# A change to a kernel

A Trainium2 kernel in raw Bass. Each change is traced through the code before it is run; then its result is given, and at the end why.

## The inputs

The reference program's inputs, by name, type and shape:

~~~text
L0_attn_x: float32 [2, 2048, 256]
L0_attn_W1_q: float32 [512, 64]
L0_attn_W2_q: float32 [512, 64]
L0_attn_W1_k: float32 [256, 64]
L0_attn_W2_k: float32 [256, 64]
L0_attn_W_v: float32 [256, 256]
L0_attn_b_v: float32 [256]
L0_attn_W_o: float32 [256, 256]
L0_attn_b_o: float32 [256]
L0_ffn_gate_w: float32 [16, 256]
L0_ffn_gate_b: float32 [16]
L0_ffn_We1: float32 [16, 256, 128]
L0_ffn_be1: float32 [16, 128]
L0_ffn_We2: float32 [16, 128, 256]
L0_ffn_be2: float32 [16, 256]
L0_ffn_We3: float32 [16, 256, 128]
L0_ffn_be3: float32 [16, 128]
L0_ffn_ws1: float32 [256, 256]
L0_ffn_bs1: float32 [256]
L0_ffn_ws2: float32 [256, 256]
L0_ffn_bs2: float32 [256]
L0_ffn_ws3: float32 [256, 256]
L0_ffn_bs3: float32 [256]
~~~

## The kernel

This version passes the check below. Parts that the changes do not touch are left out, as marked.

~~~python
from collections import namedtuple
from contextlib import ExitStack
import concourse.bass as bass
from concourse import mybir
FP32 = mybir.dt.float32
FP16 = mybir.dt.float16
BF16 = mybir.dt.bfloat16
I32 = mybir.dt.int32
ALU = mybir.AluOpType
ACT = mybir.ActivationFunctionType
AX = mybir.AxisListType.X
P = 128
BATCH, T, D = 2, 2048, 256
DC = D // P
TILES = BATCH * T // P
BT = 4
BLOCKS = TILES // BT
BW = BT * P
EPS = 1e-5
E, G, TOPK, INTER = 16, 4, 2, 128
SHARED = 2 * INTER
ROUND = 4
SLOT_TILES = -(-((TOPK * TILES * P + E * (P - 1)) // P) // ROUND) * ROUND
TO_WHOLE = 1.5 * 2.0 ** 23
LOWEST = -3.0e38
H, PL = 16, 6
DH = D // H
HG = 4
GROUPS = H // HG
HR = P // HG
QW = 512
QC = T // QW
KT = T // P
SCALE = 6.0 ** -0.5
def dma_rows(ap):
    return ap.rearrange("(n p) d -> p n d", p=P)
def over_partitions(ap, n, *shape):
    flat = ap.rearrange("(o n) -> o n", o=1) if len(ap.shape) == 1 else ap.rearrange("(o e) i -> o e i", o=1)
    return flat.to_broadcast([n, *shape])
class Core:
    pass
def setup(nc, core, x_dram, ctx):
    sb = lambda name, shape, dt=FP32: ctx.enter_context(nc.sbuf_tensor(name, shape, dt))
    core.x = sb("x_res", [P, TILES, D])
    core.ident = sb("ident", [P, P])
    core.ident16 = sb("ident16", [P, P], FP16)
    core.before = sb("before", [P, P], BF16)
    core.ones = sb("ones", [P, P], BF16)
    core.falling = sb("falling", [P, E])
    core.lower4 = sb("lower4", [P, G, G])
    core.full_tiles = sb("full_tiles", [P, TILES])
    core.tile_id = sb("tile_id", [P, SLOT_TILES])
    core.row_id = sb("row_id", [P, P])
    core.part_id = sb("part_id", [P, 1])
    core.tile_of_pair = sb("tile_of_pair", [P, TILES * TOPK])
    core.banks = ctx.enter_context(nc.psum_tensor("banks", [P, 8, 512], FP32))
    core.bank = [core.banks[:, i, :] for i in range(8)]
    x_loaded = ring_semaphores(nc, "x_loaded", BLOCKS)
    with nc.Block() as block:
        filled = nc.alloc_semaphore(name="filled")
        @block.sync
        def _(sp):
            rows = dma_rows(x_dram.rearrange("b t d -> (b t) d"))
            for b in range(BLOCKS):
                sp.dma_start(core.x[:, b * BT:(b + 1) * BT, :], rows[:, b * BT:(b + 1) * BT, :]).then_inc(x_loaded[b], 16)
        @block.gpsimd
        def _(pool):
            pool.memset(core.ident[:], 0.0)
            pool.memset(core.ident16[:], 0.0)
            pool.memset(core.before[:], 1.0)
            pool.memset(core.ones[:], 1.0)
            pool.memset(core.lower4[:], 1.0).then_inc(filled, 1)
            pool.iota(core.falling[:], [[-1, E]], base=E, channel_multiplier=0, allow_small_or_imprecise_dtypes=True)
            pool.iota(core.full_tiles[:], [[P, TILES]], base=0, channel_multiplier=0, allow_small_or_imprecise_dtypes=True)
            pool.iota(core.row_id[:], [[1, P]], base=0, channel_multiplier=0, allow_small_or_imprecise_dtypes=True)
            pool.iota(core.part_id[:], [[0, 1]], base=0, channel_multiplier=1, allow_small_or_imprecise_dtypes=True)
            pool.iota(core.tile_of_pair[:], [[1, TILES], [0, TOPK]], base=0, channel_multiplier=0, allow_small_or_imprecise_dtypes=True)
            pool.iota(core.tile_id[:], [[1, SLOT_TILES]], base=0, channel_multiplier=0, allow_small_or_imprecise_dtypes=True)
            pool.wait_ge(filled, 1)
            for eye in (core.ident, core.ident16):
                pool.affine_select(out=eye[:], in_=eye[:], compare_op=ALU.not_equal, fill=1.0, base=0,
                                   pattern=[[-1, P]], channel_multiplier=1)
            pool.affine_select(out=core.before[:], in_=core.before[:], compare_op=ALU.is_gt, fill=0.0, base=0,
                               pattern=[[1, P]], channel_multiplier=-1)
            pool.affine_select(out=core.lower4[:], in_=core.lower4[:], compare_op=ALU.is_gt, fill=0.0, base=0,
                               pattern=[[1, G], [-1, G]], channel_multiplier=0)
    return x_loaded
def norm_statistics(nc, dve, act, core, s, sem, x_loaded=None):
    if dve is not None:
        n = [0]
        def step(ins):
            n[0] += 1
            ins.then_inc(sem.stat_step, 1)
            dve.wait_ge(sem.stat_step, n[0])
        def block_statistics(i):
            for j in range(BT):
                dve.bn_stats(s.parts[:, bass.ds(i * BT + j, 1), :], core.x[:, bass.ds(i * BT + j, 1), :]
                             .rearrange("p o d -> p (o d)")).then_inc(sem.stats, 1)
# ... lines 99 to 120 left out
def semaphores(nc, tag, names):
    names = names.split()
    return namedtuple("Semaphores", names)(*[nc.alloc_semaphore(name=f"{tag}_{name}") for name in names])
def ring_semaphores(nc, name, n):
    return [nc.alloc_semaphore(name=f"{name}{k}") for k in range(n)]
def give_back(nc, *kinds):
    nc.clear_and_free_semaphores([one for kind in kinds for one in kind])
    nc.all_engine_barrier()
def block_steps(eng, emit, lag):
    for n in range(4):
        emit(n, n % 2, n // 2)
    with eng.Fori(2, BLOCKS // 2) as i:
        for q in range(2):
            emit(i * 2 + q, q, i)
    for n in range(BLOCKS, BLOCKS + lag):
        emit(n, n % 2, n // 2)
def has_block(n, lag):
    return not isinstance(n, int) or 0 <= n - lag < BLOCKS
def after(n, first):
    return not isinstance(n, int) or n >= first
def ffn(nc, core, w, xn_rows, y_slots, tag, x_loaded=None, out=None):
    ctx = ExitStack()
    with ctx:
        sb = lambda name, shape, dt=FP32: ctx.enter_context(nc.sbuf_tensor(f"{tag}_{name}", shape, dt))
        x, bank = core.x, core.bank
# ... lines 146 to 149 left out
        UP = DC * 2 * INTER + 2
# ... lines 151 to 157 left out
        PAIRS = TILES * TOPK
# ... lines 159 to 168 left out
        def ring(n, width):
            at = taken[0]
            taken[0] += n * width
            return rings[:, at:at + n * width].rearrange("p (n w) -> p n w", n=n)
# ... lines 173 to 190 left out
        sem = semaphores(nc, tag, "half_ready gate_loaded shared_loaded experts_loaded "
                         "stat_step stats var_ready root_ready gate_turned gate_ready staged turned "
                         "xnt0_ready xnt1_ready logits_ready logits_kept logits_turned logits_stored "
                         "route_step shifted exp_ready pairs_ready counted slots_ready hot_ready inverted tokens_ready "
                         "up_ready silu_ready lin_ready prod_ready down_ready z_ready z_added bs2_added "
                         "rows_turned rows_kept up_kept down_kept up_done gated_ready prod_done "
# ... lines 197 to 201 left out
        def tile(buf, t):
            return buf[:, bass.ds(t, 1), :].rearrange("p o d -> p (o d)")
# ... lines 204 to 212 left out
        def runs(n, lag):
            return not isinstance(n, int) or 0 <= n - lag < SLOT_TILES
        @block.sync
        def _(sp):
            sp.dma_start(gate_rows, w["gate_w"]).then_inc(sem.gate_loaded, 16)
            for n, name in enumerate(("bs1", "bs3")):
                sp.dma_start(bs_rows[2 * n:2 * n + 2, :], w[name].rearrange("(c p) -> c p", p=P)).then_inc(sem.gate_loaded, 16)
            for n, name in enumerate(("be1", "be3")):
                sp.dma_start(be_rows[n * E:(n + 1) * E, :], w[name]).then_inc(sem.gate_loaded, 16)
            sp.dma_start(gate_b[:], over_partitions(w["gate_b"], P, E)).then_inc(sem.gate_loaded, 16)
            sp.dma_start(bs2[:], over_partitions(w["bs2"], P, D)).then_inc(sem.gate_loaded, 16)
            sp.dma_start(ws13[:, :, 0:SHARED], w["ws1"].rearrange("(c p) f -> p c f", p=P)).then_inc(sem.shared_loaded, 16)
            sp.dma_start(ws13[:, :, SHARED:], w["ws3"].rearrange("(c p) f -> p c f", p=P)).then_inc(sem.shared_loaded, 16)
            sp.dma_start(ws2[:], w["ws2"].rearrange("(c p) d -> p c d", p=P)).then_inc(sem.shared_loaded, 16)
            def store_block(n, q, r):
                sp.wait_ge(sem.staged, n + 1)
                sp.dma_start(dma_rows(xn_rows)[:, bass.ds(n * BT, BT), :], stage[:, q, :, :]).then_inc(stage_stored[q], 16)
            block_steps(sp, store_block, 0)
            for c in range(DC):
                sp.dma_start(w_all[:, :, 2 * c * INTER:(2 * c + 1) * INTER], w["We1"][:, c * P:(c + 1) * P, :].rearrange("e p i -> p e i")
                             ).then_inc(sem.experts_loaded, 16)
                sp.dma_start(w_all[:, :, (2 * c + 1) * INTER:(2 * c + 2) * INTER], w["We3"][:, c * P:(c + 1) * P, :].rearrange("e p i -> p e i")
                             ).then_inc(sem.experts_loaded, 16)
            sp.dma_start(w_all[:, :, UP:UP + D], w["We2"].rearrange("e i d -> i e d")).then_inc(sem.experts_loaded, 16)
            sp.dma_start(w_all[:, :, UP + D:], over_partitions(w["be2"], P, E, D)).then_inc(sem.experts_loaded, 16)
            def store_rows(n, j, r):
                sp.wait_ge(sem.y_ready, n + 1)
                sp.dma_start(y_slots[bass.ds(n * P, P), :], y_rows[:, j, :]).then_inc(row_stored[j], 16)
            expert_steps(sp, store_rows, 0)
            for stored in row_stored:
                sp.wait_ge(stored, 16 * (SLOT_TILES // ROUND))
            if out is not None:
                rows = dma_rows(out.rearrange("b t d -> (b t) d"))
                for g in range(TILES // 8):
                    sp.wait_ge(sem.combined, 8 * (g + 1))
                    sp.dma_start(rows[:, g * 8:(g + 1) * 8, :], x[:, g * 8:(g + 1) * 8, :]).then_inc(sem.out_stored, 16)
                sp.wait_ge(sem.out_stored, 16 * (TILES // 8))
        TO_COUNTS, TO_TOKENS = 2, 3
        @block.tensor
        def _(pe):
# ... lines 253 to 295 left out
            def shared_up(i):
                for f in range(4):
# ... lines 298 to 305 left out
                    last.then_inc(sem.up_ready, 1)
            def shared_pairs(first, end):
                with pe.Fori(first, end) as k:
                    for q in range(2):
                        shared_up(k * 2 + q)
                        shared_down(k * 2 + q - 1)
# ... lines 312 to 318 left out
            pe.matmul(bank[6][:, :], core.before[:], assigned[:], start=True, stop=True)
            pe.matmul(bank[7][:, :], core.ones[:], assigned[:], start=True, stop=True).then_inc(sem.counted, 1)
            shared_pairs(TO_COUNTS, TO_TOKENS)
            pe.wait_ge(sem.hot_ready, 1)
# ... lines 323 to 330 left out
            def emit(n, j, r):
# ... lines 332 to 350 left out
                if runs(n, 2):
# ... lines 352 to 354 left out
                    if after(n, 4):
                        pe.wait_ge(sem.y_ready, n - 3)
                    pe.matmul(bank[4 + m][:, 0:D], prod_t[:, m, :], w_down[:, at, 0:D], start=True, stop=True).then_inc(sem.y_done, 1)
            expert_steps(pe, emit, 2)
        @block.scalar
        def _(act):
# ... lines 361 to 365 left out
            def gate_step(n, q, r):
                if has_block(n, 0):
                    act.wait_ge(sem.turned, n + 1)
                    act.activation(xnt[:, 0, bass.ds(n * BW, BW)], bank[0][:, :], ACT.Copy).then_inc(sem.xnt0_ready, 1)
                if has_block(n, 1):
                    act.wait_ge(sem.logits_ready, n)
                    if after(n, 2):
                        act.wait_ge(sem.logits_turned, n - 1)
                    act.activation(logits_t, bank[2][0:E, :], ACT.Copy).then_inc(sem.logits_kept, 1)
# ... lines 375 to 402 left out
            def emit(n, j, r):
# ... lines 404 to 413 left out
                if runs(n, 1):
# ... lines 415 to 417 left out
                    if after(n, 3):
                        act.wait_ge(sem.prod_done, n - 2)
                    act.activation(gated[:, m, :], bank[2 + m][:, 0:P], ACT.Silu, bias=w_up[:, at, UP - 2:UP - 1]).then_inc(sem.gated_ready, 1)
            expert_steps(act, emit, 1)
        @block.gpsimd
        def _(pool):
            pool.wait_ge(sem.gate_loaded, 16 * 7)
            pool.tensor_scalar(bs2[:], bs2[:], 0.5, 0.0, ALU.mult, ALU.add).then_inc(sem.half_ready, 1)
            pool.wait_ge(sem.half_ready, 1)
            with pool.Fori(0, BLOCKS) as i:
                pool.wait_ge(sem.staged, i + 1)
                part = x[:, bass.ds(i * BT, BT), :]
                pool.tensor_tensor(part, part, bs2[:].rearrange("p (o d) -> p o d", o=1).to_broadcast([P, BT, D]), ALU.add
                                   ).then_inc(sem.bs2_added, 1)
            def shared_block(i):
                pool.wait_ge(sem.silu_ready, 2 * i + 2)
                pool.wait_ge(sem.lin_ready, 2 * i + 2)
                if after(i, 1):
                    pool.wait_ge(sem.down_ready, 2 * i)
                pool.tensor_tensor(s_prod.rearrange("p c n -> p (c n)"), s_silu[:].rearrange("p c n -> p (c n)"),
                                   s_lin[:].rearrange("p c n -> p (c n)"), ALU.mult).then_inc(sem.prod_ready, 1)
            def shared_out(i):
                for j in range(2):
                    pool.wait_ge(sem.z_ready, 2 * i + j + 1)
                    pair = x[:, bass.ds(i * BT + 2 * j, 2), :].rearrange("p n d -> p (n d)")
                    pool.tensor_tensor(pair, pair, z_half[:, j, :], ALU.add).then_inc(sem.z_added, 1)
            pool.wait_ge(sem.bs2_added, BLOCKS)
            for stored in stage_stored:
                pool.wait_ge(stored, 16 * (BLOCKS // 2))
            shared_block(0)
            shared_block(1)
            shared_out(0)
            with pool.Fori(2, BLOCKS) as i:
                shared_block(i)
                shared_out(i - 1)
            shared_out(BLOCKS - 1)
            pool.wait_ge(sem.tokens_ready, 1)
            for n in range(SLOT_TILES):
                if n >= ROUND:
                    pool.wait_ge(sem.rows_turned, n - ROUND + 1)
                pool.indirect_dma_start(out=rows_in[:, n % ROUND, :], out_offset=None, in_=xn_rows,
                                        in_offset=bass.IndirectOffsetOnAxis(ap=token_of[:, n:n + 1], axis=0)
                                        ).then_inc(row_loaded[n % ROUND], 16)
            for stored in row_stored:
                pool.wait_ge(stored, 16 * (SLOT_TILES // ROUND))
            for t in range(TILES):
                if t >= 8:
                    pool.wait_ge(sem.combined, t - 7)
                for k in range(TOPK):
                    pool.indirect_dma_start(out=back[:, 2 * (t % 8) + k, :], out_offset=None, in_=y_slots,
                                            in_offset=bass.IndirectOffsetOnAxis(ap=slots[:, t, k:k + 1], axis=0)
                                            ).then_inc(fetched[t % 8], 16)
        @block.vector
        def _(dve):
            norm_statistics(nc, dve, None, core, s, sem, x_loaded)
            logits = table[0].rearrange("p (t e) -> p t e", e=E)
            def gate_step(n, q, r):
# ... lines 475 to 483 left out
                if has_block(n, 1):
                    dve.wait_ge(sem.turned, n)
                    dve.tensor_copy(xnt[:, 1, bass.ds((n - 1) * BW, BW)], bank[1][:, :]).then_inc(sem.xnt1_ready, 1)
                if has_block(n, 3):
                    dve.wait_ge(sem.logits_turned, n - 2)
# ... lines 489 to 494 left out
            def step(ins):
                n[0] += 1
                ins.then_inc(sem.route_step, 1)
                dve.wait_ge(sem.route_step, n[0])
            def by_expert(tab):
                return tab.rearrange("p (t e) -> p t e", e=E)
            def by_group(tab):
                return tab.rearrange("p (q m) -> p q m", m=E // G)
            def spread(ap, m):
                return ap.rearrange("p (n o) -> p n o", o=1).to_broadcast([P, ap.shape[1], m])
            def rows(ap, r):
                return ap.rearrange("p (o m) -> p o m", o=1).to_broadcast([P, r, ap.shape[1]])
            top, total = col[:, 0, :], col[:, 1, :]
# ... lines 508 to 512 left out
            step(dve.tensor_reduce(top, logits, AX, ALU.max))
            dve.tensor_tensor(by_expert(probs), logits, spread(top, E), ALU.subtract).then_inc(sem.shifted, 1)
            dve.wait_ge(sem.exp_ready, 1)
            step(dve.tensor_reduce(total, by_expert(probs), AX, ALU.add))
# ... lines 517 to 536 left out
            for k, pick in ((0, first), (1, second)):
# ... lines 538 to 542 left out
                if k == 0:
                    step(dve.scalar_tensor_tensor(score, first, LOWEST, score, ALU.mult, ALU.add))
            dve.tensor_tensor(assigned[:], first, second, ALU.add).then_inc(sem.pairs_ready, 1)
            for k, pick in ((0, first), (1, second)):
                step(dve.tensor_tensor(work, pick, probs, ALU.mult))
# ... lines 548 to 556 left out
            step(dve.tensor_tensor(ahead, ahead, per_tile, ALU.subtract))
            step(dve.tensor_tensor(expert_major(work), spread(count, TILES), rows(core.full_tiles[:], E), ALU.is_gt))
            step(dve.tensor_reduce(tiles_of, expert_major(work), AX, ALU.add))
            step(dve.tensor_tensor_scan(tiles_end, core.ones[:, 0:1].to_broadcast([P, E]), tiles_of, 0.0, ALU.mult, ALU.add))
# ... lines 561 to 563 left out
            step(dve.tensor_tensor(offset, bank[6][:, :], offset, ALU.add))
            for k, pick in ((0, first), (1, second)):
                step(dve.tensor_tensor(work, pick, offset, ALU.mult))
                step(dve.tensor_reduce(slots_f[:, k::TOPK], by_expert(work), AX, ALU.add))
# ... lines 568 to 589 left out
            def emit(n, j, r):
                if runs(n, 0):
                    expert = dve.value_load(expert_of[0:1, bass.ds(n, 1)], min_val=0, max_val=E - 1)
                    if after(n, ROUND):
                        dve.wait_ge(sem.y_ready, n - ROUND + 1)
                    dve.tensor_copy(w_down[:, j, :], w_all[:, bass.ds(expert, 1), UP:].rearrange("p o f -> p (o f)")).then_inc(sem.down_kept, 1)
                if runs(n, 2):
                    at, m = (j - 2) % ROUND, (j - 2) % 2
                    dve.wait_ge(sem.y_done, n - 1)
                    dve.wait_ge(sem.down_kept, n - 1)
                    if after(n, ROUND + 2):
                        dve.wait_ge(row_stored[at], 16 * (r if j >= 2 else r - 1))
                    dve.tensor_tensor(y_rows[:, at, :], bank[4 + m][:, 0:D], w_down[:, at, D:], ALU.add).then_inc(sem.y_ready, 1)
                if runs(n, 1):
                    at, m = (j - 1) % ROUND, (j - 1) % 2
                    dve.wait_ge(sem.gated_ready, n)
                    if after(n, 3):
                        dve.wait_ge(sem.y_done, n - 2)
                    dve.scalar_tensor_tensor(prod_t[:, m, :], bank[2 + m][:, P:2 * P], w_up[:, at, UP - 1:UP], gated[:, m, :], ALU.add, ALU.mult
                                             ).then_inc(sem.prod_done, 1)
            expert_steps(dve, emit, 2)
            dve.wait_ge(sem.z_added, 2 * BLOCKS)
            added = [0]
            def combine(t, i):
                xt = tile(x, t)
                dve.wait_ge(fetched[added[0] % 8], 32 * (i + 1))
                dve.scalar_tensor_tensor(xt, back[:, 2 * (added[0] % 8), :], weight[:, 0, bass.ds(t, 1)], xt, ALU.mult, ALU.add
                                         ).then_inc(sem.first_added, 1)
                dve.wait_ge(sem.first_added, t + 1)
                dve.scalar_tensor_tensor(xt, back[:, 2 * (added[0] % 8) + 1, :], weight[:, 1, bass.ds(t, 1)], xt, ALU.mult, ALU.add
                                         ).then_inc(sem.combined, 1)
                added[0] += 1
# ... lines 622 to 625 left out
def attention(nc, core, w, tag):
    q_dram = nc.dram_tensor(f"{tag}_q", (BLOCKS, GROUPS, P, BW), FP16, kind="Internal").ap()
    k_dram = nc.dram_tensor(f"{tag}_k", (BLOCKS, GROUPS, P, BW), FP16, kind="Internal").ap()
    v_dram = nc.dram_tensor(f"{tag}_v", (BLOCKS, GROUPS, BT, P, P), FP32, kind="Internal").ap()
    lines(nc, core, w, f"{tag}_lines", q_dram, k_dram, v_dram)
    attend(nc, core, w, f"{tag}_attend", q_dram, k_dram, v_dram)
def lines(nc, core, w, tag, q_dram, k_dram, v_dram):
    ctx = ExitStack()
    with ctx:
        sb = lambda name, shape, dt=FP32: ctx.enter_context(nc.sbuf_tensor(f"{tag}_{name}", shape, dt))
        x, bank = core.x, core.bank
# ... lines 637 to 640 left out
        w_prev = sb("w_prev", [P, DC, P])
        w_o, b_o = sb("w_o", [P, DC, D]), sb("b_o", [P, D])
        b_v, b_v_wide = sb("b_v", [P, DC]), sb("b_v_wide", [P, DC, P])
        goes_on = sb("goes_on", [P, BLOCKS])
# ... lines 645 to 649 left out
        feats = sb("feats", [P, 2, BT * H, HR], FP16)
        q_out, k_out = sb("q_out", [P, GROUPS, BW], FP16), sb("k_out", [P, GROUPS, BW], FP16)
        v_out = sb("v_out", [P, 2, BT, H, HR])
        sem = semaphores(nc, tag, "weights_loaded stat_step stats var_ready root_ready filled b_wide b_projected b_ready "
# ... lines 654 to 657 left out
        WEIGHTS = 16 * 10
        @block.sync
        def _(sp):
            heads = [(w["W1_q"], 0), (w["W2_q"], 64), (w["W1_k"], 128), (w["W2_k"], 192), (w["W_v"], 256)]
            for weight, at in heads:
                n = weight.shape[1]
                sp.dma_start(w_now[:, :, at:at + n], weight[0:D, :].rearrange("(c p) n -> p c n", p=P)).then_inc(sem.weights_loaded, 16)
            for weight, at in heads[0:2]:
                sp.dma_start(w_prev[:, :, at:at + 64], weight[D:2 * D, :].rearrange("(c p) n -> p c n", p=P)).then_inc(sem.weights_loaded, 16)
            sp.dma_start(w_o[:], w["W_o"].rearrange("(c p) n -> p c n", p=P)).then_inc(sem.weights_loaded, 16)
            sp.dma_start(b_v[:], w["b_v"].rearrange("(c p) -> p c", p=P), allow_slow_non_contiguous=True).then_inc(sem.weights_loaded, 16)
            sp.dma_start(b_o[:], over_partitions(w["b_o"], P, D)).then_inc(sem.weights_loaded, 16)
            def step(n, q, r):
                if has_block(n, 2):
                    sp.wait_ge(sem.q_ready, 2 * (n - 1))
                    sp.sem_inc(sem.store_turn, 1)
                    sp.dma_start(q_dram[bass.ds(n - 2, 1), :, :, :].rearrange("o g p n -> p (o g) n"), q_out[:]).then_inc(sem.q_stored, 16)
                    sp.wait_ge(sem.k_ready, 2 * (n - 1))
                    sp.sem_inc(sem.store_turn, 1)
                    sp.dma_start(k_dram[bass.ds(n - 2, 1), :, :, :].rearrange("o g p n -> p (o g) n"), k_out[:]).then_inc(sem.k_stored, 16)
                if has_block(n, 0):
                    sp.wait_ge(sem.value_ready, BT * n + BT)
                    for j in range(BT):
                        sp.dma_start(v_dram[bass.ds(n, 1), :, j, :, :].rearrange("o g p n -> p (o g) n"),
                                     v_out[:, q, j, :, :].rearrange("p (g h) r -> p g (h r)", g=GROUPS)).then_inc(v_stored[q], 16)
            block_steps(sp, step, 2)
            for stored in v_stored:
                sp.wait_ge(stored, 16 * BT * BLOCKS // 2)
            sp.wait_ge(sem.q_stored, 16 * BLOCKS)
            sp.wait_ge(sem.k_stored, 16 * BLOCKS)
        @block.gpsimd
        def _(pool):
            pool.memset(feats[:], 0.0)
            pool.memset(xt[:], 0.0)
            pool.memset(v_out[:], 1.0)
            pool.memset(goes_on[:], 1.0).then_inc(sem.filled, 1)
            pool.wait_ge(sem.filled, 1)
            pool.memset(goes_on[:, 0:BLOCKS:BLOCKS // BATCH], 0.0).then_inc(sem.filled, 1)
            pool.wait_ge(sem.b_ready, 1)
            def step(n, q, r):
                if has_block(n, 0):
                    pool.wait_ge(sem.staged, n + 1)
                    part = x[:, bass.ds(n * BT, BT), :]
                    pool.tensor_tensor(part, part, b_o[:].rearrange("p (o d) -> p o d", o=1).to_broadcast([P, BT, D]), ALU.add
                                       ).then_inc(sem.bo_added, 1)
                if has_block(n, 1):
                    pool.wait_ge(sem.points_ready, BT * n)
                    if after(n, 2):
                        pool.wait_ge(sem.squared, n - 1)
                    p1, p2 = points[:, 1 - q, :, 0, :, :], points[:, 1 - q, :, 1, :, :]
                    o = other[:].rearrange("p (a h) c -> p a h c", h=H)
                    spread = lambda ap, m: ap.to_broadcast([P, 2 * BT, H, m])
                    pool.tensor_tensor(o[:, :, :, 0:3], p1[:, :, :, 1:4], spread(p2[:, :, :, 0:1], 3), ALU.mult)
                    pool.tensor_tensor(o[:, :, :, 3:5], p1[:, :, :, 2:4], spread(p2[:, :, :, 1:2], 2), ALU.mult)
                    pool.tensor_tensor(o[:, :, :, 5:6], p1[:, :, :, 3:4], p2[:, :, :, 2:3], ALU.mult).then_inc(sem.other_ready, 1)
            block_steps(pool, step, 1)
        @block.tensor
        def _(pe):
            pe.wait_ge(sem.weights_loaded, WEIGHTS)
            pe.wait_ge(sem.b_wide, 1)
            for c in range(DC):
                last = pe.matmul(bank[2][:, 0:D], b_v_wide[:, c, :], w_o[:, c, :], start=(c == 0), stop=(c == DC - 1))
            last.then_inc(sem.b_projected, 1)
            pe.wait_ge(sem.filled, 2)
            pe.wait_ge(sem.b_ready, 1)
            def step(n, q, r):
                if has_block(n, 0):
                    pe.wait_ge(sem.staged, n + 1)
                    if after(n, 1):
                        pe.wait_ge(sem.xt_ready, 2 * n)
                    for c in range(DC):
                        for j in range(BT):
                            last = pe.transpose(bank[c][:, j * P:(j + 1) * P], stage[:, q, j, c * P:(c + 1) * P], core.ident[:])
                    last.then_inc(sem.turned, 1)
                if has_block(n, 2):
                    pe.wait_ge(sem.feats_ready, n - 1)
                    for side, first, signal in ((0, 6, sem.q_turned), (1, 4, sem.k_turned)):
                        if side == 0 and after(n, 3):
                            pe.wait_ge(sem.q_ready, 2 * (n - 2))
                        if side == 1:
                            pe.wait_ge(sem.value_ready, BT * (min(n, BLOCKS) if isinstance(n, int) else n))
                            if after(n, 3):
                                pe.wait_ge(sem.k_ready, 2 * (n - 2))
                        for g in range(GROUPS):
                            turned = bank[first + g // 2].bitcast(FP16)
                            for j in range(BT):
                                at = (g % 2) * BW + j * P
                                last = pe.transpose(turned[:, at:at + P],
                                                    feats[:, side, j * H + g * HG:j * H + (g + 1) * HG, :].rearrange("p h r -> p (h r)"),
                                                    core.ident16[:])
                            if g % 2:
                                last.then_inc(signal, 1)
                if has_block(n, 0):
                    pe.wait_ge(sem.xt_ready, 2 * n + 2)
                    for j in range(BT):
                        if after(n, 1):
                            pe.wait_ge(sem.value_ready, BT * (n - 1) + j + 1)
                        if j >= 2 and after(n, 2):
                            pe.wait_ge(sem.k_ready, 2 * (n - 2) + j - 1)
                        now = lambda c: xt[:, c, 1 + j * P:1 + (j + 1) * P]
                        pe.matmul(bank[2 + j], now(0), w_now[:, 0, :], start=True, stop=False)
                        for c in range(DC):
                            pe.matmul(bank[2 + j][:, 0:P], xt[:, c, j * P:(j + 1) * P], w_prev[:, c, :], start=False, stop=False)
                        pe.matmul(bank[2 + j], now(1), w_now[:, 1, :], start=False, stop=True).then_inc(sem.projected, 1)
            block_steps(pe, step, 2)
        @block.scalar
        def _(act):
            norm_statistics(nc, None, act, core, s, sem)
            act.wait_ge(sem.filled, 2)
            def step(n, q, r):
                if has_block(n, 0):
                    act.wait_ge(sem.turned, n + 1)
                    act.activation(xt[:, :, 0:1], xt[:, :, BW:BW + 1], ACT.Copy, scale=goes_on[:, bass.ds(n, 1)]).then_inc(sem.edge_ready, 1)
                    act.wait_ge(sem.edge_ready, n + 1)
                    for c in range(DC):
                        act.activation(xt[:, c, 1:], bank[c], ACT.Copy).then_inc(sem.xt_ready, 1)
                if has_block(n, 2):
                    for buf, first, turned, stored, signal in ((q_out, 6, sem.q_turned, sem.q_stored, sem.q_ready),
                                                               (k_out, 4, sem.k_turned, sem.k_stored, sem.k_ready)):
                        if after(n, 3):
                            act.wait_ge(stored, 16 * (n - 2))
                        for g in range(2):
                            act.wait_ge(turned, 2 * (n - 2) + g + 1)
                            act.activation(buf[:, 2 * g:2 * g + 2, :].rearrange("p g n -> p (g n)"), bank[first + g].bitcast(FP16), ACT.Copy
                                           ).then_inc(signal, 1)
                if has_block(n, 1):
                    act.wait_ge(sem.squared, n)
                    act.activation(size[:], size[:], ACT.Sqrt).then_inc(sem.size_ready, 1)
                if has_block(n, 0):
                    if after(n, 2):
                        act.wait_ge(sem.other_ready, n - 1)
                        act.wait_ge(sem.squared, n - 1)
                        act.wait_ge(v_stored[q], 16 * BT * r)
                    for j in range(BT):
                        act.wait_ge(sem.projected, BT * n + j + 1)
                        act.activation(points[:, q, j:2 * BT:BT, :, :, :].rearrange("p a b h c -> p a (b h c)"),
                                       bank[2 + j][:, 0:2 * P].rearrange("p (a n) -> p a n", a=2), ACT.Copy).then_inc(sem.points_ready, 1)
                        act.activation(v_out[:, q, j, :, 0:DH], bank[2 + j][:, 2 * P:].rearrange("p (h d) -> p h d", h=H), ACT.Copy
                                       ).then_inc(sem.value_ready, 1)
            block_steps(act, step, 2)
        STEPS = 9
        @block.vector
        def _(dve):
            dve.wait_ge(sem.weights_loaded, WEIGHTS)
            dve.tensor_copy(b_v_wide[:], b_v[:].rearrange("p (c o) -> p c o", o=1).to_broadcast([P, DC, P])).then_inc(sem.b_wide, 1)
            norm_statistics(nc, dve, None, core, s, sem)
            dve.wait_ge(sem.b_projected, 1)
            dve.tensor_tensor(b_o[:], bank[2][:, 0:D], b_o[:], ALU.add).then_inc(sem.b_ready, 1)
            dve.wait_ge(sem.filled, 2)
            def step_block(n, q, r):
                if has_block(n, 0):
                    if after(n, 2):
                        dve.wait_ge(sem.turned, n - 1)
                    for j in range(BT):
                        t = n * BT + j
                        last = dve.tensor_scalar(stage[:, q, j, :], x[:, bass.ds(t, 1), :].rearrange("p o d -> p (o d)"),
                                                 s.mean[:, bass.ds(t, 1)], s.rstd[:, bass.ds(t, 1)], ALU.subtract, ALU.mult)
                    last.then_inc(sem.staged, 1)
                if has_block(n, 1):
                    make_lines(n, 1 - q)
            def make_lines(n, ring):
                done = [0]
                def step(ins):
                    done[0] += 1
                    ins.then_inc(sem.line_step, 1)
                    dve.wait_ge(sem.line_step, (n - 1) * STEPS + done[0])
                dve.wait_ge(sem.points_ready, BT * n)
                if after(n, 2):
                    dve.wait_ge(sem.feats_ready, n - 1)
                p1, p2 = points[:, ring, :, 0, :, :], points[:, ring, :, 1, :, :]
                o = line[:].rearrange("p (a h) c -> p a h c", h=H)
                spread = lambda ap, m: ap.to_broadcast([P, 2 * BT, H, m])
                dve.tensor_tensor(o[:, :, :, 0:3], spread(p1[:, :, :, 0:1], 3), p2[:, :, :, 1:4], ALU.mult)
                dve.tensor_tensor(o[:, :, :, 3:5], spread(p1[:, :, :, 1:2], 2), p2[:, :, :, 2:4], ALU.mult)
                step(dve.tensor_tensor(o[:, :, :, 5:6], p1[:, :, :, 2:3], p2[:, :, :, 3:4], ALU.mult))
                dve.wait_ge(sem.other_ready, n)
                step(dve.tensor_tensor(line[:], line[:], other[:], ALU.subtract))
                step(dve.tensor_tensor(other[:], line[:], line[:], ALU.mult))
                dve.tensor_reduce(size[:], other[:], AX, ALU.add).then_inc(sem.squared, 1)
                dve.wait_ge(sem.size_ready, n)
                step(dve.tensor_scalar(size[:], size[:], 1e-12, None, ALU.max))
                step(dve.reciprocal(inverse[:], size[:]))
                step(dve.tensor_tensor(line[:], line[:], inverse[:].rearrange("p (n o) -> p n o", o=1)
                                       .to_broadcast([P, 2 * BT * H, PL]), ALU.mult))
                lq, lk = line[:, 0:BT * H, :], line[:, BT * H:, :]
                step(dve.tensor_scalar(lk[:, :, 1:5:3], lk[:, :, 1:5:3], -1.0, None, ALU.mult))
                if after(n, 2):
                    dve.wait_ge(sem.k_turned, 2 * (n - 1))
                twice = lambda ap: ap.rearrange("p n (o c) -> p n o c", o=1).to_broadcast([P, BT * H, 2, PL])
                lk = lk[:, :, ::-1]
                q_high = feats[:, 0, :, 0:2 * PL].rearrange("p n (a c) -> p n a c", a=2)
                q_low = feats[:, 0, :, 2 * PL:4 * PL].rearrange("p n (a c) -> p n a c", a=2)
                k_both = feats[:, 1, :, 0:4 * PL].rearrange("p n (a c) -> p n a c", a=2)
                k_high, k_low = k_both[:, :, :, 0:PL], k_both[:, :, :, PL:]
                step(dve.tensor_copy(q_high, twice(lq)))
                step(dve.tensor_copy(k_high, twice(lk)))
                dve.tensor_tensor(q_low, twice(lq), q_high, ALU.subtract)
                dve.tensor_tensor(k_low, twice(lk), k_high, ALU.subtract).then_inc(sem.feats_ready, 1)
                assert done[0] == STEPS
            block_steps(dve, step_block, 1)
    give_back(nc, sem, v_stored)
def attend(nc, core, w, tag, q_dram, k_dram, v_dram):
    ctx = ExitStack()
    with ctx:
        sb = lambda name, shape, dt=FP32: ctx.enter_context(nc.sbuf_tensor(f"{tag}_{name}", shape, dt))
        x, banks = core.x, core.banks
        SLOTS, RING, LAG = 3, 4, 2
        ALL = BATCH * GROUPS
        q_now = sb("q_now", [P, HG, T], FP16)
        k_now = sb("k_now", [P, T], FP16)
        v_now = sb("v_now", [P, KT, P])
        probs = sb("probs", [P, RING, HG, QW])
        w_o = sb("w_o", [P, GROUPS, D])
        sums, below = sb("sums", [P, QW]), sb("below", [P, QW])
        heads = sb("heads", [P, 2, QW])
        score = [banks[:, 2 * n:2 * n + 2, :] for n in range(SLOTS)]
        out_bank, proj_bank = banks[:, 6, :], banks[:, 7, :]
        sem = semaphores(nc, tag, "zeroed w_loaded mask_turn shuffle_turn load_turn scores_ready exp_done masked pv_done sums_kept chain_step heads_ready "
                    "proj_done proj_added")
        q_loaded, kv_loaded = ring_semaphores(nc, f"{tag}_q_loaded", QC), ring_semaphores(nc, f"{tag}_kv_loaded", QC)
        block = ctx.enter_context(nc.Block())
        per_chunk = QW // P
        units = [(qc, kt, max(0, kt - per_chunk * qc) * P) for qc in range(QC) for kt in range(per_chunk * (qc + 1))]
        U = len(units)
        last_of = [max(u for u, v in enumerate(units) if v[0] == qc) for qc in range(QC)]
        diagonal = [u for u, (qc, kt, _) in enumerate(units) if kt >= per_chunk * qc]
        project_at = {10: (3, 0), 11: (3, 1), 12: (0, 0), 13: (0, 1), 21: (1, 0), 22: (1, 1), 33: (2, 0), 34: (2, 1)}
        turn = {3: 0, 0: 1, 1: 2, 2: 3}
        def projected_before(g, qc, half):
            return 2 * (QC * g - 1 + turn[qc]) + half
        def batch_of(g):
            return g // GROUPS
        def groups(eng, emit, end=None):
            emit(0)
            with eng.Fori(1, end or ALL) as g:
                emit(g)
        def later(g):
            return not isinstance(g, int) or g > 0
        @block.sync
        def _(sp):
            sp.wait_ge(sem.zeroed, 1)
            for j in range(HG):
                sp.dma_start(w_o[j * HR:j * HR + DH, :, :], w["W_o"].rearrange("(g j d) n -> j d g n", j=HG, d=DH)[j]
                             ).then_inc(sem.w_loaded, 16)
            def load_q(g, m):
                i, gr = batch_of(g) * QC + m, g % GROUPS
                for j in range(HG):
                    rows = slice(j * HR, (j + 1) * HR)
                    sp.dma_start(q_now[rows, j, m * QW:(m + 1) * QW],
                                 q_dram[bass.ds(i, 1), bass.ds(gr, 1), rows, :].rearrange("o g p n -> p (o g n)")).then_inc(q_loaded[m], 16)
            def load_kv(g, m):
                i, gr = batch_of(g) * QC + m, g % GROUPS
                sp.dma_start(k_now[:, m * QW:(m + 1) * QW],
                             k_dram[bass.ds(i, 1), bass.ds(gr, 1), :, :].rearrange("o g p n -> p (o g n)")).then_inc(kv_loaded[m], 16)
                sp.dma_start(v_now[:, m * BT:(m + 1) * BT, :],
                             v_dram[bass.ds(i, 1), bass.ds(gr, 1), :, :, :].rearrange("o g t p n -> p (o g t) n")).then_inc(kv_loaded[m], 16)
            for m in range(QC):
                load_q(0, m)
                load_kv(0, m)
            with sp.Fori(0, ALL - 1) as g:
                for m in range(QC - 1):
                    sp.wait_ge(sem.scores_ready, 2 * (U * g + last_of[m] + 1))
                    sp.sem_inc(sem.load_turn, 1)
                    load_q(g + 1, m)
                for m in range(QC):
                    sp.wait_ge(sem.pv_done, U * g + last_of[QC - 2] + 1 + (m + 1) * BT)
                    sp.sem_inc(sem.load_turn, 1)
                    load_kv(g + 1, m)
                load_q(g + 1, QC - 1)
        @block.tensor
        def _(pe):
            def half_scores(g, u, half):
                qc, kt, c0 = units[u]
                hu = 2 * u + half
                if u == 0 or units[u - 1][0] != qc:
                    if half == 0:
                        pe.wait_ge(q_loaded[qc], 16 * HG * (g + 1))
                        pe.wait_ge(kv_loaded[qc], 32 * (g + 1))
                older = hu - SLOTS if hu >= SLOTS else max(h for h in range(-SLOTS, 0) if (h + 2 * U) % SLOTS == hu % SLOTS)
                if later(g) or older >= 0:
                    pe.wait_ge(sem.exp_done, 2 * U * g + older + 1)
                for j in range(2):
                    h = 2 * half + j
                    last = pe.matmul(score[hu % SLOTS][:, j, c0:QW], k_now[:, kt * P:(kt + 1) * P],
                                     q_now[:, h, qc * QW + c0:(qc + 1) * QW], start=True, stop=True)
                last.then_inc(sem.scores_ready, 1)
            def weigh(g, u):
                qc, kt, c0 = units[u]
                pe.wait_ge(sem.exp_done, 2 * (U * g + u + 1))
                if u in diagonal:
                    pe.wait_ge(sem.masked, len(diagonal) * g + diagonal.index(u) + 1)
                if kt == 0 and (later(g) or qc > 0):
                    pe.wait_ge(sem.sums_kept, QC * g + qc)
                for h in range(HG):
                    rows = slice(h * HR, (h + 1) * HR)
                    last = pe.matmul(out_bank[rows, c0:QW], v_now[:, kt, rows], probs[:, u % RING, h, c0:QW],
                                     start=(kt == 0), stop=(u == last_of[qc]))
                last.then_inc(sem.pv_done, 1)
            def project(g, qc, half):
                mine = g - 1 if qc == QC - 1 else g
                pe.wait_ge(sem.heads_ready, QC * mine + qc + 1)
                before = projected_before(g, qc, half)
                if later(before):
                    pe.wait_ge(sem.proj_added, before)
                for j in range(2):
                    at = (2 * half + j) * P
                    last = pe.matmul(proj_bank[:, j * D:(j + 1) * D], heads[:, qc % 2, at:at + P],
                                     w_o[:, bass.ds(mine % GROUPS, 1), :].rearrange("p o d -> p (o d)"), start=True, stop=True)
                last.then_inc(sem.proj_done, 1)
            def step(g, u):
                half_scores(g, u, 0)
                half_scores(g, u, 1)
                if u >= LAG:
                    weigh(g, u - LAG)
                elif later(g):
                    weigh(g - 1, U + u - LAG)
                if u in project_at:
                    qc, half = project_at[u]
                    if qc < QC - 1 or later(g):
                        project(g, qc, half)
            def group(g):
                for u in range(U):
                    step(g, u)
            pe.wait_ge(sem.w_loaded, 16 * HG)
            groups(pe, group)
            for u in range(U - LAG, U):
                weigh(ALL - 1, u)
            for half in range(2):
                project(ALL, QC - 1, half)
        @block.scalar
        def _(act):
            def group(g):
                for u, (qc, kt, c0) in enumerate(units):
                    for half in range(2):
                        hu = 2 * u + half
                        act.wait_ge(sem.scores_ready, 2 * U * g + hu + 1)
                        if half == 0 and (later(g) or u >= RING):
                            act.wait_ge(sem.pv_done, U * g + u - RING + 1)
                        act.activation(probs[:, u % RING, 2 * half:2 * half + 2, c0:QW], score[hu % SLOTS][:, :, c0:QW], ACT.Exp,
                                       scale=SCALE).then_inc(sem.exp_done, 1)
            groups(act, group)
        @block.gpsimd
        def _(pool):
            pool.memset(q_now[:], 0.0)
            pool.memset(w_o[:], 0.0).then_inc(sem.zeroed, 1)
            def group(g):
                for u in diagonal:
                    c0 = units[u][2]
                    pool.wait_ge(sem.exp_done, 2 * (U * g + u + 1))
                    pool.sem_inc(sem.mask_turn, 1)
                    part = probs[:, u % RING, :, c0:c0 + P]
                    pool.affine_select(out=part, in_=part, compare_op=ALU.is_ge, fill=0.0, base=0,
                                       pattern=[[0, HG], [1, P]], channel_multiplier=-1).then_inc(sem.masked, 1)
            groups(pool, group)
        @block.vector
        def _(dve):
            def chunk(g, qc):
                dve.wait_ge(sem.pv_done, U * g + last_of[qc] + 1)
                if later(g) or qc > 0:
                    dve.wait_ge(sem.heads_ready, QC * g + qc)
                dve.tensor_copy(sums[:], out_bank).then_inc(sem.sums_kept, 1)
                dve.wait_ge(sem.sums_kept, QC * g + qc + 1)
                dve.sem_inc(sem.shuffle_turn, 1)
                dve.stream_shuffle(below[:], sums[:], [DH] * HR).then_inc(sem.chain_step, 1)
                dve.wait_ge(sem.chain_step, 2 * (QC * g + qc) + 1)
                dve.reciprocal(below[:], below[:]).then_inc(sem.chain_step, 1)
                dve.wait_ge(sem.chain_step, 2 * (QC * g + qc) + 2)
                dve.tensor_tensor(heads[:, qc % 2, :], sums[:], below[:], ALU.mult).then_inc(sem.heads_ready, 1)
            def add(g, qc):
                mine = g - 1 if qc == QC - 1 else g
                for half in range(2):
                    dve.wait_ge(sem.proj_done, projected_before(g, qc, half) + 1)
                    t = batch_of(mine) * KT + qc * BT + 2 * half
                    pair = x[:, bass.ds(t, 2), :].rearrange("p n d -> p (n d)")
                    dve.tensor_tensor(pair, proj_bank, pair, ALU.add).then_inc(sem.proj_added, 1)
            def group(g):
                chunk(g, 0)
                if later(g):
                    add(g, QC - 1)
                add(g, 0)
                for qc in range(1, QC - 1):
                    chunk(g, qc)
                    add(g, qc)
                chunk(g, QC - 1)
            groups(dve, group)
            add(ALL, QC - 1)
    give_back(nc, sem, q_loaded, kv_loaded)
FFN_NAMES = "gate_w gate_b We1 be1 We2 be2 We3 be3 ws1 bs1 ws2 bs2 ws3 bs3"
ATTN_NAMES = "W1_q W2_q W1_k W2_k W_v b_v W_o b_o"
def macaron(nc, d, out):
    w = {n: d[f"L0_ffn_{n}"] for n in FFN_NAMES.split()}
    a = {n: d[f"L0_attn_{n}"] for n in ATTN_NAMES.split()}
    xn_rows = nc.dram_tensor("xn_rows", (BATCH * T, D), FP32, kind="Internal").ap()
    y_slots = nc.dram_tensor("y_slots", (SLOT_TILES * P, D), FP32, kind="Internal").ap()
    core = Core()
    with ExitStack() as ctx:
        x_loaded = setup(nc, core, d["L0_attn_x"], ctx)
        ffn(nc, core, w, xn_rows, y_slots, "f1", x_loaded=x_loaded)
        attention(nc, core, a, "attn")
        ffn(nc, core, w, xn_rows, y_slots, "f2", out=out)
def kernel(**inputs):
    import numpy as np
    import concourse.bacc as bacc
    from concourse.bass_utils import run_bass_kernel_spmd
    nc = bacc.Bacc("TRN2", target_bir_lowering=False, num_devices=1)
    arrays, d = {}, {}
    for name, value in inputs.items():
        a = np.ascontiguousarray(value)
        arrays[name] = a
        d[name] = nc.dram_tensor(name, a.shape, mybir.dt.from_np(a.dtype), kind="ExternalInput").ap()
    out = nc.dram_tensor("out", (BATCH, T, D), FP32, kind="ExternalOutput").ap()
    macaron(nc, d, out)
    return run_bass_kernel_spmd(nc, [arrays], core_ids=[0]).results[0]["out"]
~~~

## The check

Each version is built for the chip and then run in the instruction-level simulator with its race detector on. The run must end, and the outputs must be finite and agree with the reference within bounds. A version can fail by a data race, a semaphore race, a deadlock, NaN or inf, wrong values, a read of memory that it has not written, or a refusal by the build. The simulator fills memory that was never written with NaN and refuses most reads of bytes that still belong to an earlier tile.

## Change 1, to the kernel above

~~~diff
--- before.py
+++ after.py
@@ -813,8 +813,8 @@
                         last = dve.tensor_scalar(stage[:, q, j, :], x[:, bass.ds(t, 1), :].rearrange("p o d -> p (o d)"),
                                                  s.mean[:, bass.ds(t, 1)], s.rstd[:, bass.ds(t, 1)], ALU.subtract, ALU.mult)
                     last.then_inc(sem.staged, 1)
-                if has_block(n, 1):
-                    make_lines(n, 1 - q)
+                if has_block(n, 2):
+                    make_lines(n - 1, q)
             def make_lines(n, ring):
                 done = [0]
                 def step(ins):
@@ -854,7 +854,7 @@
                 dve.tensor_tensor(q_low, twice(lq), q_high, ALU.subtract)
                 dve.tensor_tensor(k_low, twice(lk), k_high, ALU.subtract).then_inc(sem.feats_ready, 1)
                 assert done[0] == STEPS
-            block_steps(dve, step_block, 1)
+            block_steps(dve, step_block, 2)
     give_back(nc, sem, v_stored)
 def attend(nc, core, w, tag, q_dram, k_dram, v_dram):
     ctx = ExitStack()
@@ -881,10 +881,12 @@
         U = len(units)
         last_of = [max(u for u, v in enumerate(units) if v[0] == qc) for qc in range(QC)]
         diagonal = [u for u, (qc, kt, _) in enumerate(units) if kt >= per_chunk * qc]
-        project_at = {10: (3, 0), 11: (3, 1), 12: (0, 0), 13: (0, 1), 21: (1, 0), 22: (1, 1), 33: (2, 0), 34: (2, 1)}
+        project_at = {first + j: (qc, j) for qc, first in ((QC - 1, 5), (0, 9), (1, 19), (2, 31)) for j in range(BT)}
         turn = {3: 0, 0: 1, 1: 2, 2: 3}
-        def projected_before(g, qc, half):
-            return 2 * (QC * g - 1 + turn[qc]) + half
+        def projected_before(g, qc, j):
+            return BT * (QC * g - 1 + turn[qc]) + j
+        def added_before(g, qc, j):
+            return BT // 2 * (QC * g - 1 + turn[qc]) + j // 2
         def batch_of(g):
             return g // GROUPS
         def groups(eng, emit, end=None):
@@ -941,49 +943,51 @@
                     last = pe.matmul(score[hu % SLOTS][:, j, c0:QW], k_now[:, kt * P:(kt + 1) * P],
                                      q_now[:, h, qc * QW + c0:(qc + 1) * QW], start=True, stop=True)
                 last.then_inc(sem.scores_ready, 1)
-            def weigh(g, u):
+            def weigh(g, u, half):
                 qc, kt, c0 = units[u]
-                pe.wait_ge(sem.exp_done, 2 * (U * g + u + 1))
-                if u in diagonal:
-                    pe.wait_ge(sem.masked, len(diagonal) * g + diagonal.index(u) + 1)
-                if kt == 0 and (later(g) or qc > 0):
-                    pe.wait_ge(sem.sums_kept, QC * g + qc)
+                if half == 0:
+                    pe.wait_ge(sem.exp_done, 2 * (U * g + u + 1))
+                    if u in diagonal:
+                        pe.wait_ge(sem.masked, len(diagonal) * g + diagonal.index(u) + 1)
+                    if kt == 0 and (later(g) or qc > 0):
+                        pe.wait_ge(sem.sums_kept, QC * g + qc)
+                middle = (c0 + QW) // 2
+                cols = slice(c0, middle) if half == 0 else slice(middle, QW)
                 for h in range(HG):
                     rows = slice(h * HR, (h + 1) * HR)
-                    last = pe.matmul(out_bank[rows, c0:QW], v_now[:, kt, rows], probs[:, u % RING, h, c0:QW],
-                                     start=(kt == 0), stop=(u == last_of[qc]))
-                last.then_inc(sem.pv_done, 1)
-            def project(g, qc, half):
+                    last = pe.matmul(out_bank[rows, cols], v_now[:, kt, rows], probs[:, u % RING, h, cols],
+                                     start=(kt == 0 and half == 0), stop=(u == last_of[qc] and half == 1))
+                if half == 1:
+                    last.then_inc(sem.pv_done, 1)
+            def project(g, qc, j):
                 mine = g - 1 if qc == QC - 1 else g
                 pe.wait_ge(sem.heads_ready, QC * mine + qc + 1)
-                before = projected_before(g, qc, half)
-                if later(before):
+                before = added_before(g, qc, j)
+                if j % 2 == 0 and (not isinstance(before, int) or before > 0):
                     pe.wait_ge(sem.proj_added, before)
-                for j in range(2):
-                    at = (2 * half + j) * P
-                    last = pe.matmul(proj_bank[:, j * D:(j + 1) * D], heads[:, qc % 2, at:at + P],
-                                     w_o[:, bass.ds(mine % GROUPS, 1), :].rearrange("p o d -> p (o d)"), start=True, stop=True)
-                last.then_inc(sem.proj_done, 1)
+                pe.matmul(proj_bank[:, j % 2 * D:(j % 2 + 1) * D], heads[:, qc % 2, j * P:(j + 1) * P],
+                          w_o[:, bass.ds(mine % GROUPS, 1), :].rearrange("p o d -> p (o d)"), start=True, stop=True).then_inc(sem.proj_done, 1)
             def step(g, u):
-                half_scores(g, u, 0)
-                half_scores(g, u, 1)
-                if u >= LAG:
-                    weigh(g, u - LAG)
-                elif later(g):
-                    weigh(g - 1, U + u - LAG)
+                for half in range(2):
+                    half_scores(g, u, half)
+                    if u >= LAG:
+                        weigh(g, u - LAG, half)
+                    elif later(g):
+                        weigh(g - 1, U + u - LAG, half)
                 if u in project_at:
-                    qc, half = project_at[u]
+                    qc, j = project_at[u]
                     if qc < QC - 1 or later(g):
-                        project(g, qc, half)
+                        project(g, qc, j)
             def group(g):
                 for u in range(U):
                     step(g, u)
             pe.wait_ge(sem.w_loaded, 16 * HG)
             groups(pe, group)
             for u in range(U - LAG, U):
-                weigh(ALL - 1, u)
-            for half in range(2):
-                project(ALL, QC - 1, half)
+                for half in range(2):
+                    weigh(ALL - 1, u, half)
+            for j in range(BT):
+                project(ALL, QC - 1, j)
         @block.scalar
         def _(act):
             def group(g):
@@ -1025,10 +1029,9 @@
                 dve.tensor_tensor(heads[:, qc % 2, :], sums[:], below[:], ALU.mult).then_inc(sem.heads_ready, 1)
             def add(g, qc):
                 mine = g - 1 if qc == QC - 1 else g
-                for half in range(2):
-                    dve.wait_ge(sem.proj_done, projected_before(g, qc, half) + 1)
-                    t = batch_of(mine) * KT + qc * BT + 2 * half
-                    pair = x[:, bass.ds(t, 2), :].rearrange("p n d -> p (n d)")
+                for j in range(0, BT, 2):
+                    dve.wait_ge(sem.proj_done, projected_before(g, qc, j) + 2)
+                    pair = x[:, bass.ds(batch_of(mine) * KT + qc * BT + j, 2), :].rearrange("p n d -> p (n d)")
                     dve.tensor_tensor(pair, proj_bank, pair, ALU.add).then_inc(sem.proj_added, 1)
             def group(g):
                 chunk(g, 0)
~~~

### Trace

1. Hunks in order.
 - `step_block` in `lines`: `make_lines(n, 1 - q)` under lag 1 becomes `make_lines(n - 1, q)` under lag 2. It touches points ring, `line`, `other`, `size`, `feats`, and squared/feats_ready/line_step.
 - `block_steps(dve, step_block, 2)`: one more tail trip.
 - `project_at`, `projected_before`, `added_before`: schedule and counts for bank 7.
 - `weigh`: bank 6 columns in two halves, with pv_done on the second half.
 - `project`: one matmul per call, one proj_done each.
 - `step` and the tail: weigh runs in halves, and in `step` score halves and weigh halves interleave.
 - `add`: waits for proj_done + 2 per pair.

2. `make_lines` index. BLOCKS = 32/4 = 8, so trips are n = 0..3, Fori 4..7, then 8 and 9. At n=2, has_block(2,2) holds and make_lines(1,0) handles block 0 in ring 0. At n=3 it is make_lines(2,1), block 1. At n=6 it is block 4 in ring 0. At n=9 it is make_lines(8,1), block 7 in ring 1. ACT wrote block b into `points[:, q]` with q = b % 2, so the rings agree. line_step waits are `(n - 1) * 9 + done`, from 1 to 72, still contiguous.

3. Can `points` be overwritten early by the later reader? ACT step n writes ring q, which held block n-2, after `act.wait_ge(sem.squared, n - 1)` and other_ready n-1. In the same step it has also waited for squared n, which covers block n-1. Squared for block n-2 follows DVE's last reads of its points, closed by `step` waits. Safe at every n ≥ 2.

4. Does the extra lag close a cycle? ACT step n waits squared n, now given in DVE step n+1. That DVE step first stages block n+1, waiting `turned` n (block n-1), which PE has given. Then it needs points_ready 4n from ACT step n-1, other_ready n from Pool step n, k_turned 2(n-1) from PE step n, and size_ready n from ACT right after squared. Pool step n needs staged n+1, from DVE step n. PE step n needs feats_ready n-1, from DVE step n, and value_ready 4n from ACT step n-1. None needs ACT's points of step n.
 Trip n=1: ACT waits squared 1; DVE reaches it at step 2 with turned ≥ 1 and points_ready ≥ 4. Trip n=7: squared 7 comes at DVE step 8, which stages nothing. ACT step 8 waits squared 8, from DVE step 9, whose k_turned wait 14 is met by PE step 8 (block 6). PE step 9 takes feats_ready 8. It ends.

5. Are `feats` and `stage` safe? Block n'-1 writes `feats` after k_turned 2(n'-1), meaning block n'-2 was turned; the k transposes follow the q ones, and the Trainium skill states that matmuls complete in program order. Staging n+1 reuses the slot of block n-1 after turned n. `other` is rewritten by Pool after squared n-1. These close on their waits.

6. Projection schedule. U = 40, last_of = [3, 11, 23, 39]. Keys: 5..8 for qc 3, 9..12 for qc 0, 19..22, 31..34; no overlap. weigh(39) of the former group ends at u=1, so DVE chunk(g-1,3) can give heads_ready 4g before u=5. But project qc 3 with j=2 at u=7 waits for an add, and DVE runs `chunk(g, 0)` before that add. Could chunk(g,0) be stuck? It wants pv_done 40g+4, from weigh(g,3) at u=5. Met. weigh(g,4) at u=6 wants sums_kept 4g+1, given by that same chunk's copy.
 Qc 0 finishes at u=12; chunk 1 needs weigh 11 at u=13, and weigh 12 at u=14 waits it. Qc 1 projects from 19; chunk 2 needs weigh 23 at u=25. Qc 2 projects from 31, after that. No cycle.

7. Counts on bank 7. For g=0, qc=0: added_before gives 0, 0, 1, 1; j=0 skips its wait, and j=2 waits proj_added 1. DVE waits proj_done 2, then 4. For g=1, qc=3: projected_before is 12, adds before 6, the three chunks of group 0. Middle g=4, qc=1: 4(16-1+2)=68 projections, 34 adds. End g=8, qc=3: 124 and 62, then DVE waits 126 and 128. PE writes the second half (j odd) with no wait, but DVE reads only at +2, and the previous read was closed by the even j's proj_added wait. No bank conflict. Adds still cover tile pairs j=0 and 2, each from columns 0:256 and 256:512.

8. `heads[:, qc % 2]` reuse: chunk(g,1) follows add(g,3) and add(g,0); chunk(g,2) follows add(g,1); chunk(g,0) follows add(g-1,2). Each add waits for the projections that read the slot. Closed.

9. Does `start=(kt == 0 and half == 0)` lose columns in half 1? With kt=0, c0=0 and middle=256. The Trainium skill says first_mm clears the bits over the whole bank in the quadrants written; each h owns one 32-row quadrant. Half 1 with start=False meets clear bits on 256:512 and overwrites. Nothing else starts a group in bank 6 between. Later units accumulate: c0=128 splits at 320, 256 at 384, 384 at 448, all inside written columns. Stop falls only on 448:512 of the last unit, and the skill says last_mm has no effect.

10. Order inside `weigh`. All waits stand in half 0, and half 1 follows on PE; pv_done sits on half 1's last matmul, after half 0 in completion order. ACT reusing a probs slot waits pv_done for unit u-4, and DVE's copy waits the chunk's last. Half 1 needs no second sums_kept wait, because PE already passed it.

11. Can the interleave stall? half_scores(u,0) waits exp_done through half 2u-3, and weigh(u-2,0) asks for exactly the same 2u-2. half_scores(u,1) needs exp half 2u-2, whose pv_done demand is weigh u-5, done. Mask waits depend on exp only. At u=0 of a later group, weigh(g-1,38) precedes the second score half; SP's first loads need no later pv_done. Loads of k/v chunk 3 wait 40g+40, given at u=1, before chunk 3 is read.

12. Weighing: each count, ring and bank closes. The riskiest new access is half 1 of the first weigh, written without start; `start=(kt == 0 and half == 0)` in half 0 clears its bits. The added DVE lag closes through `act.wait_ge(sem.squared, n)`. The forecast is a pass, with residual risk in how strictly the simulator treats an accumulation opened on other columns.

Verdict before the run: it passes the check (chance of passing: 89 in 100).

### Result

The version passed the check.

## Why change 1 passed

A near version failed with a data race:

~~~text
PsumBankConflict: PSUM bank conflict (core 0): PE WRITE(banks) and the earlier DVE READ(banks) both use PSUM bank 7, partitions 0-31, and nothing orders them: the earlier instruction is DVE instruction #649 and engine PE is only synchronized with DVE instructions through #648.
Prior Instruction I-7174 : DVE TensorTensor wait:S[attn_attend_proj_done]>=1 out=[dt.float32@x_res_set:[[8192, 128], [1, 256]]] in=[dt.float32@banks_set+3584:[[4096, 128], [1, 256]], dt.float32@x_res_set:[[8192, 128], [1, 256]]] op=AluOpType.add  update:S[attn_attend_proj_added]++1
[cut]
~~~

From that version to this one:

~~~diff
--- before.py
+++ after.py
@@ -882,8 +882,10 @@
         last_of = [max(u for u, v in enumerate(units) if v[0] == qc) for qc in range(QC)]
         diagonal = [u for u, (qc, kt, _) in enumerate(units) if kt >= per_chunk * qc]
-        project_at = {first + j: (qc, j) for qc, first in ((QC - 1, 7), (0, 11), (1, 19), (2, 31)) for j in range(BT)}
+        project_at = {first + j: (qc, j) for qc, first in ((QC - 1, 5), (0, 9), (1, 19), (2, 31)) for j in range(BT)}
         turn = {3: 0, 0: 1, 1: 2, 2: 3}
         def projected_before(g, qc, j):
             return BT * (QC * g - 1 + turn[qc]) + j
+        def added_before(g, qc, j):
+            return BT // 2 * (QC * g - 1 + turn[qc]) + j // 2
         def batch_of(g):
             return g // GROUPS
@@ -961,7 +963,7 @@
                 mine = g - 1 if qc == QC - 1 else g
                 pe.wait_ge(sem.heads_ready, QC * mine + qc + 1)
-                before = projected_before(g, qc, j)
-                if later(before - 1):
-                    pe.wait_ge(sem.proj_added, before - 1)
+                before = added_before(g, qc, j)
+                if j % 2 == 0 and (not isinstance(before, int) or before > 0):
+                    pe.wait_ge(sem.proj_added, before)
                 pe.matmul(proj_bank[:, j % 2 * D:(j % 2 + 1) * D], heads[:, qc % 2, j * P:(j + 1) * P],
                           w_o[:, bass.ds(mine % GROUPS, 1), :].rearrange("p o d -> p (o d)"), start=True, stop=True).then_inc(sem.proj_done, 1)
@@ -1028,8 +1030,8 @@
             def add(g, qc):
                 mine = g - 1 if qc == QC - 1 else g
-                for j in range(BT):
-                    dve.wait_ge(sem.proj_done, projected_before(g, qc, j) + 1)
-                    rows = x[:, bass.ds(batch_of(mine) * KT + qc * BT + j, 1), :].rearrange("p n d -> p (n d)")
-                    dve.tensor_tensor(rows, proj_bank[:, j % 2 * D:(j % 2 + 1) * D], rows, ALU.add).then_inc(sem.proj_added, 1)
+                for j in range(0, BT, 2):
+                    dve.wait_ge(sem.proj_done, projected_before(g, qc, j) + 2)
+                    pair = x[:, bass.ds(batch_of(mine) * KT + qc * BT + j, 2), :].rearrange("p n d -> p (n d)")
+                    dve.tensor_tensor(pair, proj_bank, pair, ALU.add).then_inc(sem.proj_added, 1)
             def group(g):
                 chunk(g, 0)
~~~

The easiest place to break was bank 7, where projections now come singly while VectorE still drains the bank.

The near version let PE run one projection ahead through `if later(before - 1):` and `pe.wait_ge(sem.proj_added, before - 1)`. VectorE meanwhile read one half after `projected_before(g, qc, j) + 1`. For g=0, qc=0, j=1, `before` is 1, so PE had no proj_added wait at all. It could write columns 256:512 while VectorE read 0:256.

The message names that read: instruction #649, waiting `attn_attend_proj_done` >= 1, offset 3584 = 7 × 512, 256 columns. The PE write is cut, so j=1 is likely. Disjoint columns do not help. The message calls it a bank conflict, and the Trainium skill's PSUM page says collisions go by bank and quadrant, disjoint columns included.

Here VectorE waits `projected_before(g, qc, j) + 2`, so it reads only when both halves are written. The even j then waits `pe.wait_ge(sem.proj_added, before)` before the bank is written again. The odd j follows on PE, and no read can begin before it finishes. For qc=0 of g=0 this gives proj_done 2, proj_added 1, proj_done 4.

In bank 6, `start=(kt == 0 and half == 0)` clears the bits once per quadrant, so half 1 overwrites.

On a chip. No chip run of this version is shown, and a pass in the simulator leaves that open.

The trace in hindsight. The forecast was right, and step 7 decided it by closing bank 7 with the +2 wait and the even j's wait. Two statements are false.

Step 7: "PE writes the second half (j odd) with no wait". `project` runs `pe.wait_ge(sem.heads_ready, QC * mine + qc + 1)` for every j; only the proj_added wait is skipped.

Step 11: "weigh(g-1,38) precedes the second score half". Only its half 0 does; half 1, which increments pv_done, comes after that score half. Nothing hangs: that score half waits exp_done 80g, the exp of unit 39, whose pv_done demand is unit 35.

The pass settles, for the simulator, step 12's doubt about half 1 accumulating without its own start. No step rested on left-out lines.

To carry over. When a PSUM bank's producer and consumer are split into finer pieces, check that no write to one half can overlap another engine's read of the other half: here the bank and quadrant decide, not the columns.
